# DLRM tower: seven 1000-row embedding tables looked up by one-hot matmuls on TensorE, with later transposes interleaved into the tower

A Trainium2 kernel in raw Bass, reviewed for correctness before it was run.

## The reference

~~~python
import numpy as np
import jax
import jax.numpy as jnp
def _softmax(x, axis=-1):
    return jax.nn.softmax(x, axis=axis)
def _gelu(x):
    return jax.nn.gelu(x, approximate=True)
def _silu(x):
    return jax.nn.silu(x)
def _sigmoid(x):
    return jax.nn.sigmoid(x)
def _layernorm(x, axis=-1, eps=1e-05):
    m = jnp.mean(x, axis=axis, keepdims=True)
    v = jnp.var(x, axis=axis, keepdims=True)
    return (x - m) / jnp.sqrt(v + eps)
def _scatter_add(tgt, idx, src, axis=0):
    return tgt.at[idx].add(src)
def _segment_sum(src, seg, n):
    return jax.ops.segment_sum(src, seg, n)
kernel_name = 'mk_dlrm_tower_d1_rec_r8_ef52c9'
def setup_inputs(seed: int=0):
    np.random.seed(seed)
    _w = jnp.asarray
    def _rec_inputs():
        import jax
        import jax.numpy as jnp
        _tk = jax.random.key(seed)
        ids = jnp.stack([jax.random.randint(jax.random.fold_in(_tk, 200 + f), (512,), 0, v, jnp.int32) for f, v in enumerate([1250, 12500, 12500, 1250, 125000, 12500, 1250, 1250, 1000, 1000, 1000, 12500, 1000, 12500, 12500, 12500, 1250, 1250, 12500, 1250, 1000, 1000, 1000, 1250, 1250, 1000])], axis=1)
        tbl_0 = 0.05 * jax.random.normal(jax.random.fold_in(_tk, 500 + 0), (1250, 128), jnp.float32)
        tbl_1 = 0.05 * jax.random.normal(jax.random.fold_in(_tk, 500 + 1), (12500, 128), jnp.float32)
        tbl_2 = 0.05 * jax.random.normal(jax.random.fold_in(_tk, 500 + 2), (12500, 128), jnp.float32)
        tbl_3 = 0.05 * jax.random.normal(jax.random.fold_in(_tk, 500 + 3), (1250, 128), jnp.float32)
        tbl_4 = 0.05 * jax.random.normal(jax.random.fold_in(_tk, 500 + 4), (125000, 128), jnp.float32)
        tbl_5 = 0.05 * jax.random.normal(jax.random.fold_in(_tk, 500 + 5), (12500, 128), jnp.float32)
        tbl_6 = 0.05 * jax.random.normal(jax.random.fold_in(_tk, 500 + 6), (1250, 128), jnp.float32)
        tbl_7 = 0.05 * jax.random.normal(jax.random.fold_in(_tk, 500 + 7), (1250, 128), jnp.float32)
        tbl_8 = 0.05 * jax.random.normal(jax.random.fold_in(_tk, 500 + 8), (1000, 128), jnp.float32)
        tbl_9 = 0.05 * jax.random.normal(jax.random.fold_in(_tk, 500 + 9), (1000, 128), jnp.float32)
        tbl_10 = 0.05 * jax.random.normal(jax.random.fold_in(_tk, 500 + 10), (1000, 128), jnp.float32)
        tbl_11 = 0.05 * jax.random.normal(jax.random.fold_in(_tk, 500 + 11), (12500, 128), jnp.float32)
        tbl_12 = 0.05 * jax.random.normal(jax.random.fold_in(_tk, 500 + 12), (1000, 128), jnp.float32)
        tbl_13 = 0.05 * jax.random.normal(jax.random.fold_in(_tk, 500 + 13), (12500, 128), jnp.float32)
        tbl_14 = 0.05 * jax.random.normal(jax.random.fold_in(_tk, 500 + 14), (12500, 128), jnp.float32)
        tbl_15 = 0.05 * jax.random.normal(jax.random.fold_in(_tk, 500 + 15), (12500, 128), jnp.float32)
        tbl_16 = 0.05 * jax.random.normal(jax.random.fold_in(_tk, 500 + 16), (1250, 128), jnp.float32)
        tbl_17 = 0.05 * jax.random.normal(jax.random.fold_in(_tk, 500 + 17), (1250, 128), jnp.float32)
        tbl_18 = 0.05 * jax.random.normal(jax.random.fold_in(_tk, 500 + 18), (12500, 128), jnp.float32)
        tbl_19 = 0.05 * jax.random.normal(jax.random.fold_in(_tk, 500 + 19), (1250, 128), jnp.float32)
        tbl_20 = 0.05 * jax.random.normal(jax.random.fold_in(_tk, 500 + 20), (1000, 128), jnp.float32)
        tbl_21 = 0.05 * jax.random.normal(jax.random.fold_in(_tk, 500 + 21), (1000, 128), jnp.float32)
        tbl_22 = 0.05 * jax.random.normal(jax.random.fold_in(_tk, 500 + 22), (1000, 128), jnp.float32)
        tbl_23 = 0.05 * jax.random.normal(jax.random.fold_in(_tk, 500 + 23), (1250, 128), jnp.float32)
        tbl_24 = 0.05 * jax.random.normal(jax.random.fold_in(_tk, 500 + 24), (1250, 128), jnp.float32)
        tbl_25 = 0.05 * jax.random.normal(jax.random.fold_in(_tk, 500 + 25), (1000, 128), jnp.float32)
        _rk = jax.random.fold_in(_tk, 7)
        r_dense_x = -0.000514642 + 1.00011 * jax.random.normal(jax.random.fold_in(_rk, 101), (512, 128), jnp.float32)
        W_top1 = 0.0456912 * jax.random.normal(jax.random.fold_in(_tk, 801), (479, 512), jnp.float32)
        W_top2 = 0.0441942 * jax.random.normal(jax.random.fold_in(_tk, 802), (512, 256), jnp.float32)
        W_top3 = 0.0625 * jax.random.normal(jax.random.fold_in(_tk, 803), (256, 1), jnp.float32)
        b_top1 = jnp.zeros((512,), jnp.float32)
        b_top2 = jnp.zeros((256,), jnp.float32)
        return (r_dense_x, ids, tbl_0, tbl_1, tbl_2, tbl_3, tbl_4, tbl_5, tbl_6, tbl_7, tbl_8, tbl_9, tbl_10, tbl_11, tbl_12, tbl_13, tbl_14, tbl_15, tbl_16, tbl_17, tbl_18, tbl_19, tbl_20, tbl_21, tbl_22, tbl_23, tbl_24, tbl_25, W_top1, b_top1, W_top2, b_top2, W_top3)
    r_dense_x, ids, tbl_0, tbl_1, tbl_2, tbl_3, tbl_4, tbl_5, tbl_6, tbl_7, tbl_8, tbl_9, tbl_10, tbl_11, tbl_12, tbl_13, tbl_14, tbl_15, tbl_16, tbl_17, tbl_18, tbl_19, tbl_20, tbl_21, tbl_22, tbl_23, tbl_24, tbl_25, W_top1, b_top1, W_top2, b_top2, W_top3 = _rec_inputs()
    def _L0_rec_setup():
        import jax, jax.numpy as jnp
        import numpy as np
        F = 26
        D = 128
        B = 2048
        _TRIU_I, _TRIU_J = np.triu_indices(F + 1, k=1)
        _TRIU_I = jnp.asarray(_TRIU_I)
        _TRIU_J = jnp.asarray(_TRIU_J)
        key = jax.random.key(seed)
        k1, k2 = jax.random.split(key)
        sparse_x = jax.random.normal(k1, (B, F, D), dtype=jnp.float32)
        dense_x = jax.random.normal(k2, (B, D), dtype=jnp.float32)
        return {'sparse_x': sparse_x, 'dense_x': dense_x}
    _L0_rec_all = _L0_rec_setup()
    _L0_rec_in = {k: v for k, v in _L0_rec_all.items() if k in ()}
    del _L0_rec_all
    return {'r_dense_x': r_dense_x, 'ids': ids, 'tbl_0': tbl_0, 'tbl_1': tbl_1, 'tbl_2': tbl_2, 'tbl_3': tbl_3, 'tbl_4': tbl_4, 'tbl_5': tbl_5, 'tbl_6': tbl_6, 'tbl_7': tbl_7, 'tbl_8': tbl_8, 'tbl_9': tbl_9, 'tbl_10': tbl_10, 'tbl_11': tbl_11, 'tbl_12': tbl_12, 'tbl_13': tbl_13, 'tbl_14': tbl_14, 'tbl_15': tbl_15, 'tbl_16': tbl_16, 'tbl_17': tbl_17, 'tbl_18': tbl_18, 'tbl_19': tbl_19, 'tbl_20': tbl_20, 'tbl_21': tbl_21, 'tbl_22': tbl_22, 'tbl_23': tbl_23, 'tbl_24': tbl_24, 'tbl_25': tbl_25, 'W_top1': W_top1, 'b_top1': b_top1, 'W_top2': W_top2, 'b_top2': b_top2, 'W_top3': W_top3}
def reference(r_dense_x, ids, tbl_0, tbl_1, tbl_2, tbl_3, tbl_4, tbl_5, tbl_6, tbl_7, tbl_8, tbl_9, tbl_10, tbl_11, tbl_12, tbl_13, tbl_14, tbl_15, tbl_16, tbl_17, tbl_18, tbl_19, tbl_20, tbl_21, tbl_22, tbl_23, tbl_24, tbl_25, W_top1, b_top1, W_top2, b_top2, W_top3):
    import jax
    import jax.numpy as jnp
    def _L0_rec_ref(sparse_x, dense_x):
        import jax, jax.numpy as jnp
        import numpy as np
        F = 26
        D = 128
        B = 2048
        _TRIU_I, _TRIU_J = np.triu_indices(F + 1, k=1)
        _TRIU_I = jnp.asarray(_TRIU_I)
        _TRIU_J = jnp.asarray(_TRIU_J)
        combined = jnp.concatenate([sparse_x, dense_x[:, None, :]], axis=1)
        interact = jnp.einsum('bfd,bgd->bfg', combined, combined)
        return interact[:, _TRIU_I, _TRIU_J]
    e = jnp.stack([tbl_0[ids[:, 0]], tbl_1[ids[:, 1]], tbl_2[ids[:, 2]], tbl_3[ids[:, 3]], tbl_4[ids[:, 4]], tbl_5[ids[:, 5]], tbl_6[ids[:, 6]], tbl_7[ids[:, 7]], tbl_8[ids[:, 8]], tbl_9[ids[:, 9]], tbl_10[ids[:, 10]], tbl_11[ids[:, 11]], tbl_12[ids[:, 12]], tbl_13[ids[:, 13]], tbl_14[ids[:, 14]], tbl_15[ids[:, 15]], tbl_16[ids[:, 16]], tbl_17[ids[:, 17]], tbl_18[ids[:, 18]], tbl_19[ids[:, 19]], tbl_20[ids[:, 20]], tbl_21[ids[:, 21]], tbl_22[ids[:, 22]], tbl_23[ids[:, 23]], tbl_24[ids[:, 24]], tbl_25[ids[:, 25]]], axis=1)
    z = _L0_rec_ref(e, r_dense_x)
    z = z.reshape(z.shape[0], -1)
    h = jnp.concatenate([z, r_dense_x], axis=1)
    h = jnp.maximum(h @ W_top1 + b_top1, 0.0)
    h = jnp.maximum(h @ W_top2 + b_top2, 0.0)
    y = h @ W_top3
    return y
_drawn_inputs = setup_inputs
def setup_inputs(seed=0):
    import zlib
    import numpy as np
    out = dict(_drawn_inputs(seed))
    spreads = {'b_top1': (0.0, 0.1), 'b_top2': (0.0, 0.1)}
    factors = {}
    for name, (base, spread) in spreads.items():
        noise = np.random.default_rng([zlib.crc32(name.encode()), seed]).standard_normal(out[name].shape)
        drawn = base * np.exp(spread * noise) if base else spread * noise
        out[name] = jnp.asarray(drawn.astype(out[name].dtype))
    for name, factor in factors.items():
        out[name] = (out[name] * factor).astype(out[name].dtype)
    return out
~~~

## The kernel before

This version passed the check below.

~~~python
from contextlib import ExitStack
import concourse.bass as bass
from concourse import mybir
F32 = mybir.dt.float32
I32 = mybir.dt.int32
ALU = mybir.AluOpType
ACT = mybir.ActivationFunctionType
P = 128
D = 128
BATCH = 512
TABLES = 26
VECTORS = TABLES + 1
DENSE = TABLES
TILES = BATCH // P
QUADS = 4
ROWS = P // QUADS
PER = 7
COLS = QUADS * PER
GROUP = QUADS
GROUPS = P // GROUP
BANK = 512
GPB = BANK // (GROUP * COLS)
UNIT_BANKS = 2
GPU = GPB * UNIT_BANKS
UNITS = GROUPS // GPU
CHUNK = BANK // P
CHUNKS = -(-VECTORS // CHUNK)
H1, H2 = 512, 256
N1, N2 = H1 // P, H2 // P
def pair_row(i, j):
    i, j = min(i, j), max(i, j)
    return i * VECTORS - i * (i + 1) // 2 + j - i - 1
def build(nc, r_dense_x, ids, tables, w1_pairs, w1_dense, w2, w3, b1, b2, out):
    with ExitStack() as ctx:
        def sb(name, shape, dt=F32):
            return ctx.enter_context(nc.sbuf_tensor(name, shape, dt))
        def psum(name, shape):
            return ctx.enter_context(nc.psum_tensor(name, shape, F32))
        def sem(name):
            return ctx.enter_context(nc.semaphore(name))
        ids_sb = sb("ids_sb", [P, TILES, TABLES], I32)
        rows = sb("rows", [P, TILES, VECTORS, D])
        xt = sb("xt", [P, BATCH, ROWS])
        z = sb("z", [P, TILES, PER, P])
        w1p_sb = sb("w1p_sb", [P, PER, H1])
        w1d_sb = sb("w1d_sb", [P, H1])
        w2_sb = sb("w2_sb", [P, N1, H2])
        w3_sb = sb("w3_sb", [P, N2])
        b1_sb = sb("b1_sb", [P, N1])
        b2_sb = sb("b2_sb", [P, N2])
        h1 = sb("h1", [P, 2, N1, P])
        h2 = sb("h2", [P, 2, N2, P])
        y = sb("y", [1, BATCH])
        ident = sb("ident", [P, P])
        ps_t = psum("ps_t", [P, 2, BANK])
        ps_g = psum("ps_g", [P, 2, UNIT_BANKS, BANK])
        ps_m = psum("ps_m", [P, 2, BANK])
        ids_landed = sem("ids_landed")
        dense_landed = sem("dense_landed")
        w1_landed = sem("w1_landed")
        w23_landed = sem("w23_landed")
        biases_landed = sem("biases_landed")
        rows_landed = [[sem(f"rows_landed_{t}_{c}") for c in range(CHUNKS)] for t in range(TILES)]
        ident_zeroed = sem("ident_zeroed")
        ident_ready = sem("ident_ready")
        pads_zeroed = sem("pads_zeroed")
        transposed = sem("transposed")
        xt_dve = sem("xt_dve")
        xt_act = sem("xt_act")
        gram_done = sem("gram_done")
        z_dve = sem("z_dve")
        z_act = sem("z_act")
        l1_done = sem("l1_done")
        h1_dve = sem("h1_dve")
        h1_act = sem("h1_act")
        l2_done = sem("l2_done")
        h2_act = sem("h2_act")
        l3_done = sem("l3_done")
        y_dve = sem("y_dve")
        y_stored = sem("y_stored")
        def chunk_slots(c):
            return range(c * CHUNK, min((c + 1) * CHUNK, VECTORS))
        def chunks_before(t, parity):
            return len([k for k in range(t * CHUNKS) if k % 2 == parity])
        def move_chunk(copy, k):
            t, c = divmod(k, CHUNKS)
            s = chunk_slots(c)
            src = ps_t[:, k % 2, 0:len(s) * P].rearrange("d (s b) -> d b s", b=P)
            return copy(xt[:, t * P:(t + 1) * P, s.start:s.stop], src)
        def move_gram(copy, n, quads):
            t, u = divmod(n, UNITS)
            for q in quads:
                for r in range(QUADS):
                    src = ps_g[ROWS * q:ROWS * (q + 1), n % 2, :, 0:GPB * GROUP * COLS].rearrange(
                        "p k (g m) -> p k g m", g=GPB)[:, :, :, q * COLS + r * PER:q * COLS + (r + 1) * PER]
                    lo = q * GROUPS + u * GPU
                    dst = z[ROWS * r:ROWS * (r + 1), t, :, lo:lo + GPU].rearrange("p c (k g) -> p k g c", k=UNIT_BANKS)
                    last = copy(dst, src)
            return last
        block = ctx.enter_context(nc.Block())
        @block.sync
        def _(sp):
            sp.dma_start(ids_sb[:], ids.rearrange("(t p) f -> p t f", p=P)).then_inc(ids_landed, 16)
            sp.dma_start(rows[:, :, DENSE, :], r_dense_x.rearrange("(t p) d -> p t d", p=P)).then_inc(dense_landed, 16)
            sp.dma_start(w1d_sb[:], w1_dense).then_inc(w1_landed, 16)
            sp.dma_start(w1p_sb[:], w1_pairs).then_inc(w1_landed, 16)
            sp.dma_start(w2_sb[:], w2.rearrange("(k p) n -> p k n", p=P)).then_inc(w23_landed, 16)
            sp.dma_start(w3_sb[:], w3).then_inc(w23_landed, 16)
            sp.dma_start(b1_sb[:], b1).then_inc(biases_landed, 16)
            sp.dma_start(b2_sb[:], b2).then_inc(biases_landed, 16)
            sp.wait_ge(y_dve, TILES)
            sp.dma_start(out, y[:]).then_inc(y_stored, 16)
            sp.wait_ge(y_stored, 16)
        @block.gpsimd
        def _(pool):
            pool.memset(ident[:], 0.0).then_inc(ident_zeroed, 1)
            pool.wait_ge(ident_zeroed, 1)
            pool.affine_select(out=ident[:], in_=ident[:], compare_op=ALU.not_equal, fill=1.0, base=0,
                               pattern=[[-1, P]], channel_multiplier=1).then_inc(ident_ready, 1)
            pool.wait_ge(ids_landed, 16)
            for t in range(TILES):
                for c in range(CHUNKS):
                    for f in chunk_slots(c):
                        if f != DENSE:
                            pool.indirect_dma_start(
                                out=rows[:, t, f, :], out_offset=None, in_=tables[f],
                                in_offset=bass.IndirectOffsetOnAxis(ap=ids_sb[:, t, f:f + 1], axis=0),
                            ).then_inc(rows_landed[t][c], 16)
        @block.tensor
        def _(pe):
            pe.wait_ge(ident_ready, 1)
            for t in range(TILES):
                for c in range(CHUNKS):
                    k = t * CHUNKS + c
                    s = chunk_slots(c)
                    pe.wait_ge(rows_landed[t][c], 16 * len([f for f in s if f != DENSE]))
                    if DENSE in s:
                        pe.wait_ge(dense_landed, 16)
                    if k >= 2:
                        pe.wait_ge(xt_act if k % 2 else xt_dve, k // 2)
                    for i, f in enumerate(s):
                        last = pe.transpose(ps_t[:, k % 2, i * P:(i + 1) * P], rows[:, t, f, :], ident[:])
                    last.then_inc(transposed, 1)
                pe.wait_ge(pads_zeroed, 1)
                pe.wait_ge(xt_dve, chunks_before(t + 1, 0))
                pe.wait_ge(xt_act, chunks_before(t + 1, 1))
                for u in range(UNITS):
                    n = t * UNITS + u
                    if n >= 2:
                        pe.wait_ge(z_dve, n - 1)
                        pe.wait_ge(z_act, n - 1)
                    for g in range(GPU):
                        b = t * P + (u * GPU + g) * GROUP
                        at = (g % GPB) * GROUP * COLS
                        last = pe.matmul(ps_g[:, n % 2, g // GPB, at:at + GROUP * COLS],
                                         xt[:, b:b + GROUP, :], xt[:, b:b + GROUP, 0:COLS], start=True, stop=True)
                    last.then_inc(gram_done, 1)
                if t == 0:
                    pe.wait_ge(w1_landed, 32)
                if t >= 1:
                    pe.wait_ge(h2_act, t)
                    pe.wait_ge(y_dve, t)
                pe.wait_ge(z_dve, (t + 1) * UNITS)
                pe.wait_ge(z_act, (t + 1) * UNITS)
                dense = xt[:, t * P:(t + 1) * P, DENSE].rearrange("d (g q) -> d q g", q=GROUP)
                for n in range(N1):
                    dst = ps_m[:, n // 2, (n % 2) * P:(n % 2 + 1) * P]
                    pe.matmul(dst, w1d_sb[:, n * P:(n + 1) * P], dense, start=True, stop=False)
                    for c in range(PER):
                        last = pe.matmul(dst, w1p_sb[:, c, n * P:(n + 1) * P], z[:, t, c, :],
                                         start=False, stop=(c == PER - 1))
                    if n % 2:
                        last.then_inc(l1_done, 1)
                if t == 0:
                    pe.wait_ge(w23_landed, 32)
                pe.wait_ge(h1_dve, t + 1)
                pe.wait_ge(h1_act, t + 1)
                for m in range(N2):
                    for n in range(N1):
                        last = pe.matmul(ps_m[:, 0, m * P:(m + 1) * P], w2_sb[:, n, m * P:(m + 1) * P],
                                         h1[:, t % 2, n, :], start=(n == 0), stop=(n == N1 - 1))
                last.then_inc(l2_done, 1)
                pe.wait_ge(h2_act, t + 1)
                for m in range(N2):
                    last = pe.matmul(ps_m[0:1, 1, 0:P], w3_sb[:, m:m + 1], h2[:, t % 2, m, :],
                                     start=(m == 0), stop=(m == N2 - 1))
                last.then_inc(l3_done, 1)
        @block.vector
        def _(dve):
            dve.memset(xt[:, :, VECTORS:ROWS], 0.0).then_inc(pads_zeroed, 1)
            for t in range(TILES):
                for k in range(t * CHUNKS, (t + 1) * CHUNKS):
                    if k % 2 == 0:
                        dve.wait_ge(transposed, k + 1)
                        move_chunk(dve.tensor_copy, k).then_inc(xt_dve, 1)
                for n in range(t * UNITS, (t + 1) * UNITS):
                    dve.wait_ge(gram_done, n + 1)
                    move_gram(dve.tensor_copy, n, (0, 1)).then_inc(z_dve, 1)
                if t == 0:
                    dve.wait_ge(biases_landed, 32)
                dve.wait_ge(l1_done, 2 * t + 1)
                for n in range(N1 // 2):
                    last = dve.tensor_scalar(h1[:, t % 2, n, :], ps_m[:, 0, n * P:(n + 1) * P],
                                             b1_sb[:, n:n + 1], 0.0, ALU.add, ALU.max)
                last.then_inc(h1_dve, 1)
                dve.wait_ge(l3_done, t + 1)
                dve.tensor_copy(y[0:1, t * P:(t + 1) * P].rearrange("p (g q) -> p q g", q=GROUP),
                                ps_m[0:1, 1, 0:P].rearrange("p (q g) -> p q g", q=GROUP)).then_inc(y_dve, 1)
        @block.scalar
        def _(act):
            for t in range(TILES):
                for k in range(t * CHUNKS, (t + 1) * CHUNKS):
                    if k % 2 == 1:
                        act.wait_ge(transposed, k + 1)
                        move_chunk(act.copy, k).then_inc(xt_act, 1)
                for n in range(t * UNITS, (t + 1) * UNITS):
                    act.wait_ge(gram_done, n + 1)
                    move_gram(act.copy, n, (2, 3)).then_inc(z_act, 1)
                if t == 0:
                    act.wait_ge(biases_landed, 32)
                act.wait_ge(l1_done, 2 * t + 2)
                for n in range(N1 // 2, N1):
                    last = act.activation(h1[:, t % 2, n, :], ps_m[:, 1, (n % 2) * P:(n % 2 + 1) * P],
                                          ACT.Relu, bias=b1_sb[:, n:n + 1])
                last.then_inc(h1_act, 1)
                act.wait_ge(l2_done, t + 1)
                for m in range(N2):
                    last = act.activation(h2[:, t % 2, m, :], ps_m[:, 0, m * P:(m + 1) * P],
                                          ACT.Relu, bias=b2_sb[:, m:m + 1])
                last.then_inc(h2_act, 1)
def kernel(**inputs):
    import numpy as np
    import concourse.bacc as bacc
    from concourse.bass_utils import run_bass_kernel_spmd
    w1 = np.asarray(inputs["W_top1"])
    pairs = VECTORS * (VECTORS - 1) // 2
    w1_pairs = np.zeros((P, PER, H1), w1.dtype)
    for column in range(VECTORS):
        for i in range(column + 1, VECTORS):
            w1_pairs[ROWS * (column // PER) + i, column % PER] = w1[pair_row(column, i)]
    arrays = {
        "r_dense_x": np.asarray(inputs["r_dense_x"]),
        "ids": np.asarray(inputs["ids"]),
        **{f"tbl_{f}": np.asarray(inputs[f"tbl_{f}"]) for f in range(TABLES)},
        "w1_pairs": w1_pairs,
        "w1_dense": w1[pairs:],
        "w2": np.asarray(inputs["W_top2"]),
        "w3": np.asarray(inputs["W_top3"]).reshape(N2, P).T,
        "b1": np.asarray(inputs["b_top1"]).reshape(N1, P).T,
        "b2": np.asarray(inputs["b_top2"]).reshape(N2, P).T,
    }
    arrays = {f"{name}_dram": np.ascontiguousarray(a) for name, a in arrays.items()}
    nc = bacc.Bacc("TRN2", target_bir_lowering=False, num_devices=1)
    aps = {name: nc.dram_tensor(name, a.shape, mybir.dt.from_np(a.dtype), kind="ExternalInput").ap()
           for name, a in arrays.items()}
    out = nc.dram_tensor("out_dram", (1, BATCH), F32, kind="ExternalOutput").ap()
    build(nc, aps["r_dense_x_dram"], aps["ids_dram"], [aps[f"tbl_{f}_dram"] for f in range(TABLES)],
          aps["w1_pairs_dram"], aps["w1_dense_dram"], aps["w2_dram"], aps["w3_dram"],
          aps["b1_dram"], aps["b2_dram"], out)
    result = run_bass_kernel_spmd(nc, [arrays], core_ids=[0])
    return result.results[0]["out_dram"].reshape(BATCH, 1)
~~~

## The change

Seven of the 1000-row tables leave the indirect-gather path. Each is loaded whole as 125 partitions by 8 row chunks and split into float32r high and low parts. It is then looked up for all 512 samples by matmuls against one-hot masks that VectorE and ScalarE build from ids broadcast through TensorE. The results land directly in the transposed layout, so only 19 gathered vectors and the dense one still need transposes. Those are spread between the lookups and the tower layers, while `z`, `h1` and `h2` shrink to make room.

~~~diff
--- before.py
+++ after.py
@@ -1,17 +1,26 @@
 from contextlib import ExitStack
 import concourse.bass as bass
 from concourse import mybir
 F32 = mybir.dt.float32
+F32R = mybir.dt.float32r
 I32 = mybir.dt.int32
 ALU = mybir.AluOpType
 ACT = mybir.ActivationFunctionType
 P = 128
 D = 128
 BATCH = 512
 TABLES = 26
 VECTORS = TABLES + 1
-DENSE = TABLES
+HOT_ROWS = 1000
+HOT = 7
+HOT_CHUNKS = 8
+HOT_P = HOT_ROWS // HOT_CHUNKS
+HOT_DVE = 5
+HOT_ACT = HOT_CHUNKS - HOT_DVE
+HOT_ORDER = (0, 1, 5, 2, 3, 6, 4, 7)
+GATHERED = TABLES - HOT
+DENSE = GATHERED
 TILES = BATCH // P
 QUADS = 4
 ROWS = P // QUADS
 PER = 7
@@ -23,40 +32,65 @@
 UNIT_BANKS = 2
 GPU = GPB * UNIT_BANKS
 UNITS = GROUPS // GPU
 CHUNK = BANK // P
-CHUNKS = -(-VECTORS // CHUNK)
+CHUNKS = -(-(GATHERED + 1) // CHUNK)
 H1, H2 = 512, 256
 N1, N2 = H1 // P, H2 // P
 def pair_row(i, j):
     i, j = min(i, j), max(i, j)
     return i * VECTORS - i * (i + 1) // 2 + j - i - 1
-def build(nc, r_dense_x, ids, tables, w1_pairs, w1_dense, w2, w3, b1, b2, out):
+def slot_tables(row_counts):
+    hot = [f for f, rows in enumerate(row_counts) if rows == HOT_ROWS][:HOT]
+    return [f for f in range(TABLES) if f not in hot], hot
+def build(nc, r_dense_x, ids, hot_ids, codes, gathered_tables, hot_tables, w1_pairs, w1_dense, w2, w3, b1, b2, out):
     with ExitStack() as ctx:
         def sb(name, shape, dt=F32):
             return ctx.enter_context(nc.sbuf_tensor(name, shape, dt))
         def psum(name, shape):
             return ctx.enter_context(nc.psum_tensor(name, shape, F32))
         def sem(name):
             return ctx.enter_context(nc.semaphore(name))
-        ids_sb = sb("ids_sb", [P, TILES, TABLES], I32)
-        rows = sb("rows", [P, TILES, VECTORS, D])
+        ids_sb = sb("ids_sb", [P, TILES, GATHERED], I32)
+        hot_ids_sb = sb("hot_ids_sb", [HOT, BATCH], I32)
+        hot_ids_r = sb("hot_ids_r", [HOT, BATCH], F32R)
+        select = sb("select", [HOT, HOT, HOT_P], F32R)
+        codes_sb = sb("codes_sb", [HOT_P, 2, HOT_CHUNKS])
+        table = sb("table", [HOT_P, 2, HOT_CHUNKS * D])
+        hi = sb("hi", [HOT_P, 2, HOT_CHUNKS * D], F32R)
+        lo = sb("lo", [HOT_P, 2, HOT_CHUNKS * D], F32R)
+        onehot = sb("onehot", [HOT_P, 2, HOT_CHUNKS, BATCH], F32R)
+        distance = sb("distance", [HOT_P, HOT_ACT, BATCH])
+        rows = sb("rows", [P, TILES, GATHERED + 1, D])
         xt = sb("xt", [P, BATCH, ROWS])
-        z = sb("z", [P, TILES, PER, P])
+        z = sb("z", [P, 2, PER, P])
         w1p_sb = sb("w1p_sb", [P, PER, H1])
         w1d_sb = sb("w1d_sb", [P, H1])
         w2_sb = sb("w2_sb", [P, N1, H2])
         w3_sb = sb("w3_sb", [P, N2])
         b1_sb = sb("b1_sb", [P, N1])
         b2_sb = sb("b2_sb", [P, N2])
-        h1 = sb("h1", [P, 2, N1, P])
-        h2 = sb("h2", [P, 2, N2, P])
+        h1 = sb("h1", [P, N1, P])
+        h2 = sb("h2", [P, N2, P])
         y = sb("y", [1, BATCH])
         ident = sb("ident", [P, P])
         ps_t = psum("ps_t", [P, 2, BANK])
         ps_g = psum("ps_g", [P, 2, UNIT_BANKS, BANK])
         ps_m = psum("ps_m", [P, 2, BANK])
         ids_landed = sem("ids_landed")
+        hot_ids_landed = sem("hot_ids_landed")
+        codes_landed = sem("codes_landed")
+        table_landed = [sem(f"table_landed_{i}") for i in range(2)]
+        hot_ids_ready = sem("hot_ids_ready")
+        select_ready = sem("select_ready")
+        hi_ready = sem("hi_ready")
+        lo_ready = sem("lo_ready")
+        ids_spread = sem("ids_spread")
+        hot_dve = sem("hot_dve")
+        hot_act = sem("hot_act")
+        distances = sem("distances")
+        looked_up = sem("looked_up")
+        xt_hot = sem("xt_hot")
         dense_landed = sem("dense_landed")
         w1_landed = sem("w1_landed")
         w23_landed = sem("w23_landed")
         biases_landed = sem("biases_landed")
@@ -78,9 +112,9 @@
         l3_done = sem("l3_done")
         y_dve = sem("y_dve")
         y_stored = sem("y_stored")
         def chunk_slots(c):
-            return range(c * CHUNK, min((c + 1) * CHUNK, VECTORS))
+            return range(c * CHUNK, min((c + 1) * CHUNK, GATHERED + 1))
         def chunks_before(t, parity):
             return len([k for k in range(t * CHUNKS) if k % 2 == parity])
         def move_chunk(copy, k):
             t, c = divmod(k, CHUNKS)
@@ -93,16 +127,31 @@
                 for r in range(QUADS):
                     src = ps_g[ROWS * q:ROWS * (q + 1), n % 2, :, 0:GPB * GROUP * COLS].rearrange(
                         "p k (g m) -> p k g m", g=GPB)[:, :, :, q * COLS + r * PER:q * COLS + (r + 1) * PER]
                     lo = q * GROUPS + u * GPU
-                    dst = z[ROWS * r:ROWS * (r + 1), t, :, lo:lo + GPU].rearrange("p c (k g) -> p k g c", k=UNIT_BANKS)
+                    dst = z[ROWS * r:ROWS * (r + 1), t % 2, :, lo:lo + GPU].rearrange("p c (k g) -> p k g c", k=UNIT_BANKS)
                     last = copy(dst, src)
             return last
+        def transposes_after(t, step):
+            chunks = [k for k in range((t + 1) * CHUNKS, min((t + 2) * CHUNKS, TILES * CHUNKS)) if k >= HOT]
+            cut = {"gram": (None, -2), "layer 1": (-2, -1), "layer 2": (-1, None)}[step]
+            return chunks[slice(*cut)]
         block = ctx.enter_context(nc.Block())
         @block.sync
         def _(sp):
-            sp.dma_start(ids_sb[:], ids.rearrange("(t p) f -> p t f", p=P)).then_inc(ids_landed, 16)
+            def load_table(i):
+                src = hot_tables[i].rearrange("(p c) d -> p (c d)", c=HOT_CHUNKS)
+                if i >= 2:
+                    sp.wait_ge(lo_ready, i - 1)
+                whole = HOT_P // 16 * 16
+                sp.dma_start(table[0:whole, i % 2, :], src[0:whole]).then_inc(table_landed[i % 2], 16)
+                sp.dma_start(table[whole:HOT_P, i % 2, :], src[whole:HOT_P]).then_inc(table_landed[i % 2], 16)
+            sp.dma_start(hot_ids_sb[:], hot_ids).then_inc(hot_ids_landed, 16)
+            load_table(0)
+            load_table(1)
             sp.dma_start(rows[:, :, DENSE, :], r_dense_x.rearrange("(t p) d -> p t d", p=P)).then_inc(dense_landed, 16)
+            for i in range(2, HOT):
+                load_table(i)
             sp.dma_start(w1d_sb[:], w1_dense).then_inc(w1_landed, 16)
             sp.dma_start(w1p_sb[:], w1_pairs).then_inc(w1_landed, 16)
             sp.dma_start(w2_sb[:], w2.rearrange("(k p) n -> p k n", p=P)).then_inc(w23_landed, 16)
             sp.dma_start(w3_sb[:], w3).then_inc(w23_landed, 16)
@@ -122,27 +171,56 @@
                 for c in range(CHUNKS):
                     for f in chunk_slots(c):
                         if f != DENSE:
                             pool.indirect_dma_start(
-                                out=rows[:, t, f, :], out_offset=None, in_=tables[f],
+                                out=rows[:, t, f, :], out_offset=None, in_=gathered_tables[f],
                                 in_offset=bass.IndirectOffsetOnAxis(ap=ids_sb[:, t, f:f + 1], axis=0),
                             ).then_inc(rows_landed[t][c], 16)
         @block.tensor
         def _(pe):
+            def spread_ids(i):
+                for e in range(2):
+                    last = pe.matmul(ps_g[0:HOT_P, e, i % 2, :], select[:, i, :], hot_ids_r[:], start=True, stop=True)
+                last.then_inc(ids_spread, 1)
+            def look_up(i):
+                pe.wait_ge(hi_ready, i + 1)
+                pe.wait_ge(lo_ready, i + 1)
+                if i >= 2:
+                    pe.wait_ge(xt_hot, i - 1)
+                for c in HOT_ORDER:
+                    if c < HOT_DVE:
+                        pe.wait_ge(hot_dve, i * HOT_DVE + c + 1)
+                    else:
+                        pe.wait_ge(hot_act, i * HOT_ACT + c - HOT_DVE + 1)
+                    for half in (hi, lo):
+                        last = pe.matmul(ps_m[:, i % 2, :], half[:, i % 2, c * D:(c + 1) * D], onehot[:, i % 2, c, :],
+                                         start=(c == HOT_ORDER[0] and half is hi),
+                                         stop=(c == HOT_ORDER[-1] and half is lo))
+                last.then_inc(looked_up, 1)
+            def transpose_chunk(k):
+                t, c = divmod(k, CHUNKS)
+                s = chunk_slots(c)
+                pe.wait_ge(rows_landed[t][c], 16 * len([f for f in s if f != DENSE]))
+                if DENSE in s:
+                    pe.wait_ge(dense_landed, 16)
+                if k >= 2:
+                    pe.wait_ge(xt_act if k % 2 else xt_dve, k // 2)
+                for i, f in enumerate(s):
+                    last = pe.transpose(ps_t[:, k % 2, i * P:(i + 1) * P], rows[:, t, f, :], ident[:])
+                last.then_inc(transposed, 1)
+            pe.wait_ge(hot_ids_ready, 1)
+            pe.wait_ge(select_ready, 1)
+            spread_ids(0)
+            spread_ids(1)
             pe.wait_ge(ident_ready, 1)
+            for i in range(HOT):
+                look_up(i)
+                if i + 2 < HOT:
+                    spread_ids(i + 2)
+                transpose_chunk(i)
             for t in range(TILES):
-                for c in range(CHUNKS):
-                    k = t * CHUNKS + c
-                    s = chunk_slots(c)
-                    pe.wait_ge(rows_landed[t][c], 16 * len([f for f in s if f != DENSE]))
-                    if DENSE in s:
-                        pe.wait_ge(dense_landed, 16)
-                    if k >= 2:
-                        pe.wait_ge(xt_act if k % 2 else xt_dve, k // 2)
-                    for i, f in enumerate(s):
-                        last = pe.transpose(ps_t[:, k % 2, i * P:(i + 1) * P], rows[:, t, f, :], ident[:])
-                    last.then_inc(transposed, 1)
-                pe.wait_ge(pads_zeroed, 1)
+                pe.wait_ge(pads_zeroed, 1 + t // 2)
+                pe.wait_ge(xt_hot, HOT)
                 pe.wait_ge(xt_dve, chunks_before(t + 1, 0))
                 pe.wait_ge(xt_act, chunks_before(t + 1, 1))
                 for u in range(UNITS):
                     n = t * UNITS + u
@@ -154,8 +232,10 @@
                         at = (g % GPB) * GROUP * COLS
                         last = pe.matmul(ps_g[:, n % 2, g // GPB, at:at + GROUP * COLS],
                                          xt[:, b:b + GROUP, :], xt[:, b:b + GROUP, 0:COLS], start=True, stop=True)
                     last.then_inc(gram_done, 1)
+                for k in transposes_after(t, "gram"):
+                    transpose_chunk(k)
                 if t == 0:
                     pe.wait_ge(w1_landed, 32)
                 if t >= 1:
                     pe.wait_ge(h2_act, t)
@@ -166,82 +246,161 @@
                 for n in range(N1):
                     dst = ps_m[:, n // 2, (n % 2) * P:(n % 2 + 1) * P]
                     pe.matmul(dst, w1d_sb[:, n * P:(n + 1) * P], dense, start=True, stop=False)
                     for c in range(PER):
-                        last = pe.matmul(dst, w1p_sb[:, c, n * P:(n + 1) * P], z[:, t, c, :],
+                        last = pe.matmul(dst, w1p_sb[:, c, n * P:(n + 1) * P], z[:, t % 2, c, :],
                                          start=False, stop=(c == PER - 1))
                     if n % 2:
                         last.then_inc(l1_done, 1)
+                for k in transposes_after(t, "layer 1"):
+                    transpose_chunk(k)
                 if t == 0:
                     pe.wait_ge(w23_landed, 32)
                 pe.wait_ge(h1_dve, t + 1)
                 pe.wait_ge(h1_act, t + 1)
                 for m in range(N2):
                     for n in range(N1):
                         last = pe.matmul(ps_m[:, 0, m * P:(m + 1) * P], w2_sb[:, n, m * P:(m + 1) * P],
-                                         h1[:, t % 2, n, :], start=(n == 0), stop=(n == N1 - 1))
+                                         h1[:, n, :], start=(n == 0), stop=(n == N1 - 1))
                 last.then_inc(l2_done, 1)
+                for k in transposes_after(t, "layer 2"):
+                    transpose_chunk(k)
                 pe.wait_ge(h2_act, t + 1)
                 for m in range(N2):
-                    last = pe.matmul(ps_m[0:1, 1, 0:P], w3_sb[:, m:m + 1], h2[:, t % 2, m, :],
+                    last = pe.matmul(ps_m[0:1, 1, 0:P], w3_sb[:, m:m + 1], h2[:, m, :],
                                      start=(m == 0), stop=(m == N2 - 1))
                 last.then_inc(l3_done, 1)
         @block.vector
         def _(dve):
-            dve.memset(xt[:, :, VECTORS:ROWS], 0.0).then_inc(pads_zeroed, 1)
-            for t in range(TILES):
-                for k in range(t * CHUNKS, (t + 1) * CHUNKS):
+            def move_chunks(chunks):
+                for k in chunks:
                     if k % 2 == 0:
                         dve.wait_ge(transposed, k + 1)
                         move_chunk(dve.tensor_copy, k).then_inc(xt_dve, 1)
+            def cut_lo(i):
+                dve.wait_ge(hi_ready, i + 1)
+                if i >= 2:
+                    dve.wait_ge(looked_up, i - 1)
+                dve.tensor_tensor(lo[:, i % 2, :], table[:, i % 2, :], hi[:, i % 2, :].bitcast(F32),
+                                  ALU.subtract).then_inc(lo_ready, 1)
+            half = BATCH // 2
+            dve.memset(xt[:, 0:half, VECTORS:ROWS], 0.0).then_inc(pads_zeroed, 1)
+            dve.wait_ge(ident_ready, 1)
+            dve.tensor_copy(select[:], ident[0:HOT, 0:HOT, None].broadcast_to([HOT, HOT, HOT_P])).then_inc(select_ready, 1)
+            dve.wait_ge(hot_ids_landed, 16)
+            dve.tensor_copy(hot_ids_r[:], hot_ids_sb[:]).then_inc(hot_ids_ready, 1)
+            dve.wait_ge(codes_landed, 16)
+            for i in range(HOT):
+                dve.wait_ge(ids_spread, i + 1)
+                if i >= 2:
+                    dve.wait_ge(looked_up, i - 1)
+                for c in range(HOT_DVE):
+                    if i == 0 and c == 2:
+                        cut_lo(0)
+                    dve.tensor_scalar(onehot[:, i % 2, c, :], ps_g[0:HOT_P, 0, i % 2, :], codes_sb[:, 0, c:c + 1],
+                                      None, ALU.is_equal).then_inc(hot_dve, 1)
+                if i + 1 < HOT:
+                    cut_lo(i + 1)
+                move_chunks(range(i - 1, i) if i else ())
+            dve.memset(xt[:, half:BATCH, VECTORS:ROWS], 0.0).then_inc(pads_zeroed, 1)
+            move_chunks(range(HOT - 1, HOT))
+            for t in range(TILES):
                 for n in range(t * UNITS, (t + 1) * UNITS):
                     dve.wait_ge(gram_done, n + 1)
                     move_gram(dve.tensor_copy, n, (0, 1)).then_inc(z_dve, 1)
+                move_chunks(transposes_after(t, "gram"))
                 if t == 0:
                     dve.wait_ge(biases_landed, 32)
                 dve.wait_ge(l1_done, 2 * t + 1)
                 for n in range(N1 // 2):
-                    last = dve.tensor_scalar(h1[:, t % 2, n, :], ps_m[:, 0, n * P:(n + 1) * P],
+                    last = dve.tensor_scalar(h1[:, n, :], ps_m[:, 0, n * P:(n + 1) * P],
                                              b1_sb[:, n:n + 1], 0.0, ALU.add, ALU.max)
                 last.then_inc(h1_dve, 1)
+                move_chunks(transposes_after(t, "layer 1"))
+                move_chunks(transposes_after(t, "layer 2"))
                 dve.wait_ge(l3_done, t + 1)
                 dve.tensor_copy(y[0:1, t * P:(t + 1) * P].rearrange("p (g q) -> p q g", q=GROUP),
                                 ps_m[0:1, 1, 0:P].rearrange("p (q g) -> p q g", q=GROUP)).then_inc(y_dve, 1)
         @block.scalar
         def _(act):
-            for t in range(TILES):
-                for k in range(t * CHUNKS, (t + 1) * CHUNKS):
+            def move_chunks(chunks):
+                for k in chunks:
                     if k % 2 == 1:
                         act.wait_ge(transposed, k + 1)
                         move_chunk(act.copy, k).then_inc(xt_act, 1)
+            def cut_hi(i):
+                act.wait_ge(table_landed[i % 2], 32 * (i // 2 + 1))
+                if i >= 2:
+                    act.wait_ge(looked_up, i - 1)
+                act.copy(hi[:, i % 2, :], table[:, i % 2, :]).then_inc(hi_ready, 1)
+            def move_hot(i):
+                act.wait_ge(looked_up, i + 1)
+                act.copy(xt[:, :, DENSE + 1 + i], ps_m[:, i % 2, :]).then_inc(xt_hot, 1)
+            act.dma_start(ids_sb[:], ids).then_inc(ids_landed, 16)
+            act.dma_start(codes_sb[:], codes).then_inc(codes_landed, 16)
+            cut_hi(0)
+            act.wait_ge(codes_landed, 16)
+            for i in range(HOT):
+                act.wait_ge(ids_spread, i + 1)
+                if i >= 2:
+                    act.wait_ge(looked_up, i - 1)
+                if i >= 1:
+                    act.wait_ge(hot_act, i * HOT_ACT)
+                for c in range(HOT_ACT):
+                    act.activation(distance[:, c, :], ps_g[0:HOT_P, 1, i % 2, :], ACT.Abs,
+                                   bias=codes_sb[:, 1, HOT_DVE + c:HOT_DVE + c + 1]).then_inc(distances, 1)
+                    if c >= 1:
+                        act.wait_ge(distances, i * HOT_ACT + c)
+                        act.activation(onehot[:, i % 2, HOT_DVE + c - 1, :], distance[:, c - 1, :], ACT.Relu,
+                                       scale=-1.0, bias=1.0).then_inc(hot_act, 1)
+                act.wait_ge(distances, (i + 1) * HOT_ACT)
+                act.activation(onehot[:, i % 2, HOT_CHUNKS - 1, :], distance[:, HOT_ACT - 1, :], ACT.Relu,
+                               scale=-1.0, bias=1.0).then_inc(hot_act, 1)
+                if i >= 1:
+                    move_hot(i - 1)
+                if i + 1 < HOT:
+                    cut_hi(i + 1)
+                move_chunks(range(i - 1, i) if i else ())
+            move_hot(HOT - 1)
+            move_chunks(range(HOT - 1, HOT))
+            for t in range(TILES):
                 for n in range(t * UNITS, (t + 1) * UNITS):
                     act.wait_ge(gram_done, n + 1)
                     move_gram(act.copy, n, (2, 3)).then_inc(z_act, 1)
+                move_chunks(transposes_after(t, "gram"))
                 if t == 0:
                     act.wait_ge(biases_landed, 32)
                 act.wait_ge(l1_done, 2 * t + 2)
                 for n in range(N1 // 2, N1):
-                    last = act.activation(h1[:, t % 2, n, :], ps_m[:, 1, (n % 2) * P:(n % 2 + 1) * P],
+                    last = act.activation(h1[:, n, :], ps_m[:, 1, (n % 2) * P:(n % 2 + 1) * P],
                                           ACT.Relu, bias=b1_sb[:, n:n + 1])
                 last.then_inc(h1_act, 1)
+                move_chunks(transposes_after(t, "layer 1"))
                 act.wait_ge(l2_done, t + 1)
                 for m in range(N2):
-                    last = act.activation(h2[:, t % 2, m, :], ps_m[:, 0, m * P:(m + 1) * P],
+                    last = act.activation(h2[:, m, :], ps_m[:, 0, m * P:(m + 1) * P],
                                           ACT.Relu, bias=b2_sb[:, m:m + 1])
                 last.then_inc(h2_act, 1)
+                move_chunks(transposes_after(t, "layer 2"))
 def kernel(**inputs):
     import numpy as np
     import concourse.bacc as bacc
     from concourse.bass_utils import run_bass_kernel_spmd
+    gathered, hot = slot_tables([inputs[f"tbl_{f}"].shape[0] for f in range(TABLES)])
+    vector_of_slot = gathered + [TABLES] + hot
+    ids = np.asarray(inputs["ids"])
     w1 = np.asarray(inputs["W_top1"])
     pairs = VECTORS * (VECTORS - 1) // 2
     w1_pairs = np.zeros((P, PER, H1), w1.dtype)
     for column in range(VECTORS):
         for i in range(column + 1, VECTORS):
-            w1_pairs[ROWS * (column // PER) + i, column % PER] = w1[pair_row(column, i)]
+            w1_pairs[ROWS * (column // PER) + i, column % PER] = w1[pair_row(vector_of_slot[column], vector_of_slot[i])]
+    row_numbers = np.arange(HOT_ROWS, dtype=np.float32).reshape(HOT_P, HOT_CHUNKS)
     arrays = {
         "r_dense_x": np.asarray(inputs["r_dense_x"]),
-        "ids": np.asarray(inputs["ids"]),
+        "ids": ids[:, gathered].reshape(TILES, P, GATHERED).transpose(1, 0, 2),
+        "hot_ids": ids[:, hot].T,
+        "codes": np.stack([row_numbers, -row_numbers], axis=1),
         **{f"tbl_{f}": np.asarray(inputs[f"tbl_{f}"]) for f in range(TABLES)},
         "w1_pairs": w1_pairs,
         "w1_dense": w1[pairs:],
         "w2": np.asarray(inputs["W_top2"]),
@@ -253,9 +412,10 @@
     nc = bacc.Bacc("TRN2", target_bir_lowering=False, num_devices=1)
     aps = {name: nc.dram_tensor(name, a.shape, mybir.dt.from_np(a.dtype), kind="ExternalInput").ap()
            for name, a in arrays.items()}
     out = nc.dram_tensor("out_dram", (1, BATCH), F32, kind="ExternalOutput").ap()
-    build(nc, aps["r_dense_x_dram"], aps["ids_dram"], [aps[f"tbl_{f}_dram"] for f in range(TABLES)],
+    build(nc, aps["r_dense_x_dram"], aps["ids_dram"], aps["hot_ids_dram"], aps["codes_dram"],
+          [aps[f"tbl_{f}_dram"] for f in gathered], [aps[f"tbl_{f}_dram"] for f in hot],
           aps["w1_pairs_dram"], aps["w1_dense_dram"], aps["w2_dram"], aps["w3_dram"],
           aps["b1_dram"], aps["b2_dram"], out)
     result = run_bass_kernel_spmd(nc, [arrays], core_ids=[0])
     return result.results[0]["out_dram"].reshape(BATCH, 1)
~~~

## The check

The check is the build for the chip, then a run in the instruction-level simulator with its race detector on. The run must end, and the outputs must be finite and agree with the reference within bounds. The ways it can end:

A. it passes
B. a data race: two accesses to the same memory (SBUF, PSUM or DRAM) that nothing orders, a PSUM bank conflict among them
C. a semaphore race: a wait that different increments can meet, or an increment or clear that is not ordered with a wait and can change what the wait sees
D. deadlock or hang: instructions wait on each other for ever, whether the build finds the cycle, the simulator stops, or the run times out
E. NaN or inf turns up in an output or on the way
F. wrong values: finite, but they differ from the reference by more than the check allows
G. a read of memory that was never written or still holds another tile's data, or an access out of bounds
H. the build refuses the kernel: no space, an operand or instruction that the hardware rules do not allow, or a check of the builder such as low-precision accumulation
I. the chip stops the program with an error

## The review, before the run

**Space.** The SBUF tensors sum to about 211,260 bytes per partition. The largest are `xt` 65,536, `rows` 40,960, `onehot` 32,768, `w1p_sb` 14,336, and `table`, `hi` and `lo` at 8,192 each. The Trainium skill's SBUF page leaves about 208 KiB, or 212,992 bytes, so this fits with roughly 1.7 KB spare. PSUM uses 2+4+2 = 8 banks.

**`table`.**
- Each load is two DMAs (112 + 13 partitions), 32 counts. Slot 0 serves tables 0, 2, 4, 6 and reaches 128, matching `32 * (i // 2 + 1)`.
- Reload i waits `lo_ready >= i - 1`. `cut_lo(i-2)` itself waited for `hi_ready`, so both readers are done and the earlier semaphore wait has already passed.

**`hi`, `lo`, `onehot`.** All are indexed `i % 2`. Every rewrite waits `looked_up >= i - 1`, meaning `look_up(i-2)` has finished. DVE's own read of `hi` is covered because `look_up` waits for `lo_ready`.

**`distance`.**
- It has one copy. Reuse waits `hot_act >= i * HOT_ACT`.
- The Relu for chunk c-1 waits `distances >= i * HOT_ACT + c`, which is the right count. The last one waits `(i + 1) * HOT_ACT`.

**`ps_g`.**
- The spread writes banks (0, i%2) for DVE and (1, i%2) for ACT, so the reads of the spread ids by the two engines never share a bank.
- `spread_ids(i+2)` follows `look_up(i)`, which has waited for all five `hot_dve` and all three `hot_act` counts. Old ids are therefore consumed.
- The first Gram units reuse these banks after `look_up(6)`, so they are safe too.

**`ps_m`.**
- `look_up(i)` waits `xt_hot >= i - 1`. Layer 1 follows `xt_hot >= 7`.
- The accumulation group starts at chunk 0/hi and stops at chunk 7/lo, the first and last in `HOT_ORDER`.

**Transposes.**
- There are 5 chunks per tile. Chunks 0–6 go in the lookup loop.
- `transposes_after` then gives 7 | 8 | 9, then 10–12 | 13 | 14, then 15–17 | 18 | 19, then nothing. Each appears once on PE and once on its copier, in the same order.
- The `k // 2` waits match, and tile 1 needs 5 even and 5 odd moves.

**Progress.**
- ACT's `move_hot(i-1)` needs masks and halves produced in earlier trips. `cut_hi(i+1)` needs a load released by `cut_lo(i-1)`.
- Chunk 9 is transposed after layer 2, before ACT waits on it. Chunk 14 is transposed before layer 3, before DVE waits on `l3_done`. No cycle was found.

**Shrunken buffers.**
- `z[t % 2]`: Gram of tile t follows layer 1 of tile t-2 on PE, and the copiers also see it through `l1_done` and `l3_done`.
- `h1`: layer 1 of tile t waits `h2_act >= t`, so layer 2 of t-1 has finished.
- `h2`: PE waits `y_dve >= t`, so layer 3 of t-1 has finished.

**Pads.** The halves cover tiles 0–1 and 2–3. `1 + t // 2` gives 1, 1, 2, 2.

**Indices.**
- Eight tables have 1000 rows, and the first seven are taken, leaving 19 gathered. Slots are 19 gathered, dense at 19, hot at 20–26.
- `vector_of_slot` permutes `w1_pairs` accordingly, and `pair_row` sorts its arguments.
- `(p c) d` makes row 8p+c, the same as `row_numbers`. The `ids` reshape matches batch t·128+p.
- `lo` inside `move_gram` is local and does not disturb the tensor `lo`.

**Numerics.**
- Ids up to 999 and the 0/1 selector need few mantissa bits. `Relu(1 - |id - row|)` is exactly one-hot on integers.
- Hi plus lo recovers nearly all of fp32, and only finite values meet the zeros.
- All float32r operands are written by compute instructions with that dtype.

**Least trusted place.** The float32r `spread_ids` matmul, `select[:, i, :]`, has K = 7 and an odd 125 output partitions, which an operand rule could dislike. Its output starts at partition 0 and N = 512 is even, and nothing in the documentation at hand forbids it. The thin SBUF margin comes second.

Chances: A 85%, B 3%, C 1%, D 2%, E 1%, F 2%, G 1%, H 5%, I 0%.

Forecast: A

## The result

The version passed the check.

## An earlier try

An earlier version of this change failed with a data race:

~~~text
RaceCondition: Single-core race (core 0)
WRITE(distance) without proper synchronization with prior op READ(distance) which is Activation instruction #8, but this WRITE is only synchronized with Activation instructions through #7.
Prior Instruction I-1288 : ACT Activation wait:S[distances]>=2 out=[dt.float32r@onehot_set+3072:[[8192, 125], [1, 512]]] in=[dt.float32@distance_set+512:[[1536, 125], [1, 512]], 1, -1, 0] func=ActivationFunctionType.Relu  update:S[hot_act]++1
Current Instruction I-1295 : ACT Activation out=[dt.float32@distance_set+512:[[1536, 125], [1, 512]]] in=[dt.float32@ps_g_set+1536:[[2048, 125], [1, 512]], dt.float32@codes_sb_set+14:[[16, 125], [1, 1]], 1, 0] func=ActivationFunctionType.Abs  update:S[distances]++1
~~~

From that version to this one:

~~~diff
--- before.py
+++ after.py
@@ -343,6 +343,8 @@
                 act.wait_ge(ids_spread, i + 1)
                 if i >= 2:
                     act.wait_ge(looked_up, i - 1)
+                if i >= 1:
+                    act.wait_ge(hot_act, i * HOT_ACT)
                 for c in range(HOT_ACT):
                     act.activation(distance[:, c, :], ps_g[0:HOT_P, 1, i % 2, :], ACT.Abs,
                                    bias=codes_sb[:, 1, HOT_DVE + c:HOT_DVE + c + 1]).then_inc(distances, 1)
~~~

## Which parts matter

Each of these was run through the same check:

- the change without its part at lines 170 to 196 (from `last = pe.matmul(dst, w1p_sb[:, c, n * P:(n + 1) * P], z[:, t, c, :],`) of the kernel before: was refused by the build ("IndexError: too many indices for AP: access pattern is 3-dimensional, but 4 were indexed /   line 385, in kernel: build(nc, aps["r_dense_x_dram"], aps["ids_dram"], aps["hot_ids_dram"], aps["codes_dram"], /   line 178, in build: @block.tensor")
- the change without its part at lines 199 to 216 (from `if t == 0:`) of the kernel before: was refused by the build ("IndexError: too many indices for AP: access pattern is 3-dimensional, but 4 were indexed /   line 377, in kernel: build(nc, aps["r_dense_x_dram"], aps["ids_dram"], aps["hot_ids_dram"], aps["codes_dram"], /   line 272, in build: @block.vector")

## Why

**`distance`, where the earlier try failed.** ScalarE writes `distance` with Abs and reads it back with Relu. The buffer has no `i % 2` copy, so each trip rewrites what the previous trip read.

The race report can be decoded.
- The reader waits `distances` >= 2. From `i * HOT_ACT + c` that is i = 0, c = 2. Its output offset 3072 is mask chunk 6, and its input offset 512 is `distance[:, 1, :]`.
- The writer takes `codes_sb` at offset 14 = 8 + 5 + 1, so c = 1. It reads `ps_g` at 1536, the odd-trip bank of the second copy. This fits trip 1.

Abs of chunk 1 was therefore free to overwrite chunk 1 while the previous trip's Relu was not known to be finished. The report says the writer was synchronised "only" through instruction #7, and the Relu is #8. In code order, Abs of chunk 2 is issued just before that Relu. The `act.wait_ge(distances, (i + 1) * HOT_ACT)` behind it proves that Abs done, but not the Relu. Matching #7 to that Abs is inferred from code order.

The waits already present could not help. `looked_up >= i - 1` proves the masks of trips up to i-2 but not those of trip i-1, and it is absent at i = 1. The added `act.wait_ge(hot_act, i * HOT_ACT)` requires all three Relus of every earlier trip. It cannot block for ever, because those increments come from ScalarE instructions earlier in code order. A wait of `(i - 1) * HOT_ACT` would be 0 at i = 1 and restore the shown race (not run).

**Two-slot buffers.** `hi`, `lo` and `onehot` are rewritten only after `looked_up >= i - 1`, that is, after `look_up(i-2)`. VectorE's own read of `hi` is covered because the lookup waits `pe.wait_ge(lo_ready, i + 1)`. A reload of `table` waits `sp.wait_ge(lo_ready, i - 1)`. The cut behind that count had itself waited for `hi_ready`, so both readers are done. Using `i - 2` there would let a load land under a live read (not run).

**PSUM.** Spread ids occupy bank (e, `i % 2`). VectorE reads e = 0 and ScalarE reads e = 1, so their reads of the spread ids do not share a bank. `spread_ids(i + 2)` follows `look_up(i)`, which waited for all eight masks. The accumulator `ps_m[:, i % 2, :]` is protected by `pe.wait_ge(xt_hot, i - 1)`.

**Smaller `z`, `h1`, `h2`.**
- Before `z` of tile t is written, its copiers have seen `l1_done` of tile t-1, which in PE order follows layer 1 of t-2.
- Layer 1 of tile t waits `h2_act` >= t, so layer 2 of t-1 has read `h1`.
- The `y_dve` >= t wait does the same for `h2`.

By the figures below, space made the shrinking of `z` necessary. The tensors sum to 211,260 bytes per partition against about 212,992 on the Trainium skill's SBUF page. Four copies of `z` would add 7,168 and exceed it (arithmetic, not run).

**Parts left out.** Restoring either old block was refused with "too many indices for AP". The old code still indexes `h1[:, t % 2, n, :]`, as a TensorE read in the first and a VectorE write in the second, while `h1` now has three dimensions. These runs show that the shape change and its uses must move together. They say nothing about waits.

**Values.** Relu(1 - |id - row|) is exactly one-hot on integers, and `vector_of_slot` permutes `w1_pairs` to match the new slots. The pass shows that the result is within bounds. It does not show how much the `lo` half contributes, nor which of the remaining waits are strictly needed.

## On a chip

The pass leaves open whether the chip's float32r matmul keeps the ids up to 999 exact and makes hi plus lo as close to fp32 as the simulator does; nothing shown states the float32r precision. It also leaves speed open, since no timing is shown.

## The review in hindsight

The forecast was right. The deciding step was the `distance` entry: "It has one copy. Reuse waits `hot_act >= i * HOT_ACT`." That is precisely the line whose absence made the earlier try race, and the review tied it to the single copy of the buffer. It also checked the `distances` counts for the read after the write.

It stopped short of saying why `looked_up` would not have covered the same reuse, which is the argument that makes the line necessary.

The SBUF sum of 211,260 bytes is correct, and the build accepted the kernel. The place it trusted least, the K = 7 float32r matmul with 125 output partitions, caused no trouble. The remark that hi plus lo recovers nearly all of fp32 was stated without support; the pass shows only that the result was good enough.

## What to carry to other kernels

When a scratch buffer has one copy while its neighbours alternate between two, check that its rewrite waits for last trip's reader, not the reader two trips back. This holds even when reader and writer sit on the same engine: in the earlier try the race detector reported two ScalarE instructions against each other. A wait on an earlier producer in the queue does not prove that a consumer issued after it has finished. When a buffer loses a dimension, update every use in every engine's block; here the build refused the extra index.
